# A change to a kernel

A Trainium2 kernel in raw Bass. Each change is traced through the code before it is run; then its result is given, and at the end why.

## The inputs

The reference program's inputs, by name, type and shape:

~~~text
x: float32 [2, 512, 128]
ctx_1024: float32 [2, 77, 128]
g_xattn: float32 [4]
g_ffn: float32 [4]
L0_xattn_Wq: float32 [128, 128]
L0_xattn_Wk: float32 [128, 128]
L0_xattn_Wv: float32 [128, 128]
L0_xattn_Wp: float32 [128, 128]
L0_xattn_focusing_factor: float32 []
L0_ffn_norm_weight: float32 [128]
L0_ffn_router_weight: float32 [16, 128]
L0_ffn_router_bias: float32 [16]
L0_ffn_fc1_weight: float32 [16, 512, 128]
L0_ffn_fc1_bias: float32 [16, 512]
L0_ffn_fc2_weight: float32 [16, 128, 512]
L0_ffn_fc2_bias: float32 [16, 128]
L1_xattn_Wq: float32 [128, 128]
L1_xattn_Wk: float32 [128, 128]
L1_xattn_Wv: float32 [128, 128]
L1_xattn_Wo: float32 [128, 128]
L1_xattn_pre_g: float32 [128]
L1_xattn_pre_b: float32 [128]
L1_xattn_ln_g: float32 [128]
L1_xattn_ln_b: float32 [128]
L1_ffn_Wq: float32 [128, 128]
L1_ffn_bq: float32 [128]
L1_ffn_Wk: float32 [128, 128]
L1_ffn_bk: float32 [128]
L1_ffn_Wv: float32 [128, 128]
L1_ffn_bv: float32 [128]
L1_ffn_Wo: float32 [128, 128]
L1_ffn_bo: float32 [128]
L1_ffn_Wg: float32 [128, 8]
L1_ffn_bg: float32 [8]
L1_ffn_W1: float32 [8, 128, 512]
L1_ffn_b1: float32 [8, 512]
L1_ffn_W2: float32 [8, 512, 128]
L1_ffn_b2: float32 [8, 128]
L1_ffn_g1: float32 [128]
L1_ffn_be1: float32 [128]
L1_ffn_g2: float32 [128]
L1_ffn_be2: float32 [128]
L2_xattn_W_q: float32 [128, 128]
L2_xattn_W_k: float32 [128, 128]
L2_xattn_W_v: float32 [128, 128]
L2_xattn_W_o: float32 [128, 128]
L2_xattn_b_o: float32 [128]
L2_ffn_router_w: float32 [128, 9]
L2_ffn_router_b: float32 [9]
L2_ffn_w1: float32 [8, 128, 512]
L2_ffn_w2: float32 [8, 512, 128]
L3_xattn_ln_gamma: float32 [128]
L3_xattn_ln_beta: float32 [128]
L3_xattn_w_q: float32 [128, 1024]
L3_xattn_w_kv: float32 [128, 2048]
L3_xattn_w_out: float32 [1024, 128]
L3_xattn_b_out: float32 [128]
L3_xattn_gate: float32 [1]
L3_ffn_w_router: float32 [128, 8]
L3_ffn_w1: float32 [8, 128, 512]
L3_ffn_b1: float32 [8, 512]
L3_ffn_w2: float32 [8, 512, 128]
L3_ffn_b2: float32 [8, 128]
~~~

## The kernel

This version passes the check below. Parts that the changes do not touch are left out, as marked.

~~~python
from contextlib import ExitStack
import numpy as np
import concourse.bass as bass
from concourse import mybir
F32 = mybir.dt.float32
BF16 = mybir.dt.bfloat16
ALU = mybir.AluOpType
ACT = mybir.ActivationFunctionType
AX = mybir.AxisListType
P = 128
D = 128
B = 2
N = 512
T = B * N
NT = T // P
# ... lines 16 to 31 left out
W_PARTS = [("ctxT", B * C), ("L0_WqT", D), ("L0_WkT", D), ("L0_WvT", D), ("L0_WpT", D), ("L0_routerT", E0),
# ... lines 33 to 36 left out
           ("pre_g", 1), ("pre_b", 1), ("L3_gamma", 1), ("L3_beta", 1),
# ... lines 38 to 55 left out
def shape_constants():
    c = np.zeros((P, C_COLS), np.float32)
# ... lines 58 to 60 left out
    p = np.arange(P)
    put("ident", np.eye(P))
    put("mask16", p[:, None] // 8 == np.arange(16)[None])
    put("mask8", p[:, None] // 16 == np.arange(8)[None])
    put("mask2", p[:, None] // 64 == np.arange(2)[None])
    put("blocks", p[:, None] // 8 == p[None] // 8)
    put("order8", np.tile(7 - np.arange(8), (P, 1)))
    put("order9", np.tile(8 - np.arange(9), (P, 1)))
    inv = 1.0 / 10000.0 ** (np.arange(0, 8, 2, dtype=np.float32) / np.float32(8))
    freqs = np.arange(N, dtype=np.float32)[:, None] * inv.astype(np.float32)[None]
    emb = np.concatenate([freqs, freqs], -1).astype(np.float32)
    sign = np.where(np.arange(8) < 4, -1.0, 1.0)
    put("cos", np.repeat(np.cos(emb).T, 16, 0))
    put("sin", np.repeat((np.sin(emb) * sign).T, 16, 0))
    put("iota", np.tile(1 + np.arange(SLOTS), (P, 1)))
    slot_expert = np.arange(T) // SLOTS
    put("diag", np.tile(np.arange(E0)[:, None] == slot_expert[None], (3, 1)))
    sel = np.zeros((E0, PAIRS, P))
# ... lines 79 to 83 left out
def build(nc, wpack, rpack, cpack, ones_in, ctx_rows, x_in, up0, up, b_l0, b2_l1, b2_l3, scratch, out):
    with ExitStack() as ctx:
# ... lines 86 to 88 left out
        def sem(name):
            if name not in sems:
                sems[name] = ctx.enter_context(nc.semaphore(name))
            return sems[name]
# ... lines 93 to 100 left out
        XH = sb("XH", [P, NT, D])
        HTR = sb("HTR", [P, T])
# ... lines 103 to 129 left out
        PS = ctx.enter_context(nc.psum_tensor("PS", [P, 8, 512], F32))
        def w(name, a=0, b=None):
            at, n = W_AT[name]
            return Wt[:, at + a:at + (n if b is None else b)]
# ... lines 134 to 167 left out
        HS = XH[:, 0:HT, :].rearrange("p t d -> p (t d)")
        HST = XH[:, HT:NT, :].rearrange("p t d -> p (t d)")
        YP = big(P, PAIRS * 3 * D, BF16).rearrange("p (q i d) -> p q i d", q=PAIRS, i=3)
        def cross_buffers(at, tiles_at, k, heads, chunks):
# ... lines 172 to 174 left out
            raw = [big(P, chunks * B * C).rearrange("p (c b k) -> p c b k", c=chunks, b=B) for _ in range(2)]
# ... lines 176 to 187 left out
            qc = big(P, chunks * T).rearrange("p (b c n) -> p b c n", b=B, c=chunks)
# ... lines 189 to 200 left out
        big_at[0] = 0
        HB = [big(P, FC * N).rearrange("p (c n) -> p c n", c=FC) for _ in range(2)]
        IDB = sb("IDB", [P, P], BF16)
        MX = [sb(f"MX{i}", [P, HT, 4]) for i in range(2)]
        MLEFT = sb("MLEFT", [P, HT, 4])
        MTS = sb("MTS", [12, 2, N], BF16)
        MT = [MTS[:, i, :] for i in range(2)]
        FS = sb("FS", [P, 3, 12])
        MPB = sb("MPB", [P, HT, 3, 4], BF16)
        def bc(ap, n, axis):
            a = ap.unsqueeze(axis)
            shape = list(a.shape)
            shape[axis] = n
            return a.to_broadcast(shape)
        def half(b):
            return slice(HT * b, HT * b + HT)
        def cols(b):
            return slice(N * b, N * b + N)
        def tiles(bank):
            return PS[:, bank, :].rearrange("p (t d) -> p t d", t=HT)
        def expert_ready(eng, n):
            eng.wait_ge(sem(f"expert_loaded{n % RING}"), 16 * (n // RING + 1))
        def inputs_ready(eng):
            for name in ("x_loaded", "consts_loaded", "weights_loaded"):
                eng.wait_ge(sem(name), 16)
            eng.wait_ge(sem("rows_loaded"), 16 * 2)
        def rest_ready(eng):
            eng.wait_ge(sem("rest_loaded"), 16 * 5)
        MOE_ORDER = [(e, 0) for e in range(6)] + [(0, 1), (1, 1), (2, 1), (6, 0), (7, 0)] + [(e, 1) for e in range(3, E)]
        BIAS_AT, PREPARE_AT, VW_AT, NEXT_AT = 4, 5, 9, 14
        HALF_DONE = MOE_ORDER.index((E - 1, 0))
        VALUES_AT = 4
        QK_BANKS = ((0, 2), (6, 0))
        def MAX_AHEAD(g, p):
# ... lines 235 to 245 stand in the diff
            def do(self, ins):
                ins.then_inc(self.s, 1)
                self.n += 1
                self.eng.wait_ge(self.s, self.n)
            def settle(self, name):
                self.told[name] = self.told.get(name, 0) + 1
                self.eng.wait_ge(sem(name), self.told[name])
            def mark(self, ins):
                ins.then_inc(self.s, 1)
                self.n += 1
                return self.n
            def until(self, count):
                self.eng.wait_ge(self.s, count)
        block = ctx.enter_context(nc.Block())
        @block.sync
        def _(sp):
            sp.dma_start(X[:, :, :], x_in).then_inc(sem("x_loaded"), 16)
            sp.dma_start(Ct[:, 0:C_FIRST], cpack[:, 0:C_FIRST]).then_inc(sem("consts_loaded"), 16)
            sp.dma_start(Wt[:, 0:W_FIRST], wpack[:, 0:W_FIRST]).then_inc(sem("weights_loaded"), 16)
            sp.dma_start(CX[:, :, :], ctx_rows).then_inc(sem("rows_loaded"), 16)
            sp.dma_start(Rt[:, :], rpack.to_broadcast([P, R_COLS])).then_inc(sem("rows_loaded"), 16)
            sp.dma_start(B0[:, :], b_l0).then_inc(sem("rest_loaded"), 16)
            sp.dma_start(B2[:, 0, :], b2_l1).then_inc(sem("rest_loaded"), 16)
            sp.dma_start(B2[:, 1, :], b2_l3).then_inc(sem("rest_loaded"), 16)
            sp.dma_start(Ct[:, C_FIRST:], cpack[:, C_FIRST:]).then_inc(sem("rest_loaded"), 16)
            sp.dma_start(Wt[:, W_FIRST:], wpack[:, W_FIRST:]).then_inc(sem("rest_loaded"), 16)
            def load_experts(lo, hi):
                for n in range(lo, hi):
                    if n >= RING:
                        sp.wait_ge(sem("expert_used"), n - RING + 1)
                    src = up0[n] if n < E0 else up[n - E0]
                    sp.dma_start(RINGW[:, n % RING, :], src).then_inc(sem(f"expert_loaded{n % RING}"), 16)
            load_experts(0, E0 + RING)
            sp.wait_ge(sem("qk_pieces"), 1)
# ... lines 280 to 304 left out
        def _(pool):
# ... lines 306 to 310 left out
            norms = [0]
            def ln(b, double=False):
                norms[0] += 1
                pool.wait_ge(sem("ln_var"), norms[0])
# ... lines 315 to 326 left out
            pool.wait_ge(sem("ctx_var"), 1)
            inv_root(SM[0:C, 40:42], SM[0:C, 32:36].rearrange("p (b v) -> p b v", v=2)[:, :, 1], C, B)\
                .then_inc(sem("ctx_rstd"), 1)
            for b in range(B):
                ln(b, True)
            pool.wait_ge(sem("xn_ready"), 2)
            st.do(nc.gpsimd.tensor_copy(XP[:, :, 0, :], XH[:, :, :]))
            st.do(nc.gpsimd.tensor_tensor(ACC[:, :, :], XH[:, :, :], XP[:, :, 0, :], ALU.subtract))
            st.do(nc.gpsimd.tensor_copy(XP[:, :, 1, :], ACC[:, :, :]))
            st.do(nc.gpsimd.tensor_tensor(ACC[:, :, :], ACC[:, :, :], XP[:, :, 1, :], ALU.subtract))
            nc.gpsimd.tensor_copy(XP[:, :, 2, :], ACC[:, :, :]).then_inc(sem("xp_ready"), 1)
            def cross_setup(k, heads, chunks):
                x = CROSS[k]
                for vt in x["vt"]:
                    st.do(nc.gpsimd.memset(vt, 0.0))
                for ch in range(chunks):
                    hs = slice(2 * ch, 2 * ch + 2) if chunks > 1 else slice(0, heads)
                    n = hs.stop - hs.start
                    mask = c({2: "mask2", 8: "mask8", 16: "mask16"}[n])
                    pool.wait_ge(sem(f"kv{k}_raw"), ch // 3 + 1)
                    for b in range(B):
                        ins = nc.gpsimd.tensor_tensor(x["kt"][:, b, hs, :], bc(x["raw"][0][:, ch, b, :], n, 1), bc(mask, C, 2), ALU.mult)
                        units = [(hs.start // 8, hs)] if n == 2 else [(u, slice(8 * u, 8 * u + 8)) for u in range(heads // 8)]
                        for u, part in units:
                            m = part.stop - part.start
                            at = (part.start - 8 * u) * C
                            dst = x["vt"][ch % len(x["vt"])][:, b, u, at:at + m * C].rearrange("p (h k) -> p h k", h=m)
                            ins = nc.gpsimd.tensor_tensor(dst, bc(x["raw"][1][:, ch, b, :], m, 1),
                                                          bc(mask[:, part.start - hs.start:part.stop - hs.start], C, 2), ALU.mult)
                ins.then_inc(sem(f"kv{k}_masked"), 1)
            def cross_units(k, heads):
                x = CROSS[k]
                ln(1, k != 2)
                for u in range(NT * heads // 8):
# ... lines 361 to 367 stand in the diff
            def pads(k):
                for n, s in enumerate(CROSS[k]["sc"]):
                    ins = nc.gpsimd.memset(s[:, UK:UW], 0.0)
                ins.then_inc(sem("pads_ready"), 1)
            cross_setup(1, 8, 1)
            ln(0, True)
            pads(1)
            cross_units(1, 8)
            for n in (3, 4):
                for b in range(B):
                    ln(b)
            pool.wait_ge(sem("k_turned"), 1)
            for i in range(3):
                ins = nc.gpsimd.tensor_copy(PIE[3 + i][:, cols(1)], KR)
                if i < 2:
                    st.do(ins)
                    st.do(nc.gpsimd.tensor_tensor(KR, KR, PIE[3 + i][:, cols(1)], ALU.subtract))
            ins.then_inc(sem("k_pieces"), 1)
            for g in range(8):
                pool.wait_ge(sem("max_done"), 8 * g + 8)
                if g:
                    pool.wait_ge(sem("max_turned"), g)
                m = MX[g % 2]
                st.do(nc.gpsimd.tensor_copy(MPB[:, :, 0, :], m[:, :, :]))
                st.do(nc.gpsimd.tensor_tensor(MLEFT[:, :, :], m[:, :, :], MPB[:, :, 0, :], ALU.subtract))
                st.do(nc.gpsimd.tensor_copy(MPB[:, :, 1, :], MLEFT[:, :, :]))
                st.do(nc.gpsimd.tensor_tensor(MLEFT[:, :, :], MLEFT[:, :, :], MPB[:, :, 1, :], ALU.subtract))
                nc.gpsimd.tensor_copy(MPB[:, :, 2, :], MLEFT[:, :, :]).then_inc(sem("max_pieces"), 1)
            for b in range(B):
                ln(b)
            cross_setup(2, 16, 1)
            pads(2)
            for n in range(2):
                ln(0)
# ... lines 402 to 409 left out
        def _(act):
# ... lines 411 to 416 left out
            def transposed(b, dst, scale=None, bias=None, bank=None):
                turns[0] += 1
                act.wait_ge(sem("tp_done"), turns[0])
                src = PS[:, 6 + b if bank is None else bank, :]
                if scale is None:
                    ins = nc.scalar.activation(dst[:, cols(b)], src, ACT.Copy)
                else:
                    ins = nc.scalar.activation(dst[:, cols(b)], src, ACT.Identity, bias=bias, scale=scale)
                ins.then_inc(sem("tr_ready"), 1)
            def cross_raw(k, r, chunks):
                x = CROSS[k]
                lo, hi = 3 * r, min(3 * r + 3, chunks)
                act.wait_ge(sem(f"kv{k}_done"), r + 1)
                for i in range(2):
                    src = PS[:, 6 + i, 0:(hi - lo) * B * C].rearrange("p (c b k) -> p c b k", c=hi - lo, b=B)
                    ins = nc.scalar.activation(x["raw"][i][:, lo:hi, :, :], src, ACT.Copy)
                ins.then_inc(sem(f"kv{k}_raw"), 1)
            def cross_vw(k, n, units):
                x = CROSS[k]
                b, u = n // units, n % units
                act.wait_ge(sem(f"vw{k}_done"), n + 1)
                nc.scalar.activation(x["vw"][:, b, u, 0:3, :], PS[:, 6, 0:3 * D].rearrange("p (i d) -> p i d", i=3), ACT.Copy)
                nc.scalar.activation(x["vw"][:, b, u, 3:5, :], PS[:, 7, 0:2 * D].rearrange("p (i d) -> p i d", i=2),
                                     ACT.Copy).then_inc(sem(f"vw{k}_ready"), 1)
            def cross_tiles(k, heads, chunks, scale, turn_in):
                x = CROSS[k]
                units = NT * heads // 8
                def q_out(j, bank):
                    act.wait_ge(sem(f"q{k}_done"), j + 1)
                    nc.scalar.activation(x["qc"][:, j // chunks, j % chunks, :], PS[:, bank, :], ACT.Copy, scale=scale)\
                        .then_inc(sem(f"q{k}_ready"), 1)
                turn_in(0)
                for j in range(chunks):
                    q_out(j, j)
                for s in range(units + 3):
                    if s < units:
                        act.wait_ge(sem(f"s{k}_shifted"), s + 1)
                        a = x["sc"][s % 4]
                        nc.scalar.activation(a[:, 0:4 * C], a[:, 0:4 * C], ACT.Exp)
                        if s >= 4:
                            act.wait_ge(sem(f"p{k}_normed"), s - 3)
                        for h in range(4, 8):
                            e = a[:, h * C:(h + 1) * C]
                            raw = e if k == 1 else PS[:, 2 * (s % 2) + 1, (h - 4) * C:(h - 3) * C]
# ... lines 461 to 472 stand in the diff
                            act.wait_ge(sem(f"pv{k}_done"), u - 2)
                        for n, (lo, hi) in enumerate(((0, 3), (3, 5))):
# ... lines 475 to 480 stand in the diff
                nc.scalar.activation(t1, t2, ACT.Ln, bias=SM[0:rows, 63:64]).then_inc(sem("focus_ln"), 1)
            def focus_exp(fi, rows, groups):
                t1, t2 = FT[fi]
                act.wait_ge(sem("focus_max"), fi + 1)
                for g in range(groups):
                    ins = nc.scalar.activation(t2[:, g * D:(g + 1) * D], t1[:, g * D:(g + 1) * D], ACT.Exp,
                                               bias=FS[0:rows, fi, 4 + g:5 + g], accum_out=FS[0:rows, fi, 8 + g:9 + g])
                ins.then_inc(sem("focus_exp"), 1)
            for b in range(B):
                transposed(b, HTR)
            for f in (focus_ln, focus_exp):
                f(0, C, B)
                for b in range(B):
                    f(1 + b, P, HT)
            for b in range(B):
                transposed(b, QT)
            for b in range(B):
                transposed(b, YT)
            rest_ready(act)
            for b in range(B):
                transposed(b, HTR)
                act.wait_ge(sem("l0_logits"), b + 1)
                nc.scalar.activation(LG[:, cols(b)], PS[0:E0, b, :], ACT.Identity, bias=B0[:, F + D:F + D + 1])\
                    .then_inc(sem("l0_logits_ready"), 1)
            def router_exp(k, n):
                act.wait_ge(sem("router_shifted"), k + 1)
                nc.scalar.activation(GM[:, :, 0:n], GL[:, :, 0:n], ACT.Exp).then_inc(sem("router_exp"), 1)
            act.wait_ge(sem("ctx_turned"), 1)
            nc.scalar.activation(CTXN[:, :], PS[:, 5, 0:B * C], ACT.Identity, bias=w("pre_b"), scale=w("pre_g"))\
                .then_inc(sem("ctxn_ready"), 1)
            router_exp(0, E0)
            cross_raw(1, 0, 1)
            for n in range(2):
                act.wait_ge(sem("gathered"), n + 1)
                nc.scalar.activation(XET[:, cols(n)], PS[:, 4 + n, :], ACT.Copy).then_inc(sem("gathered_ready"), 1)
            def slots_out(q):
                act.wait_ge(sem("slots_turned"), q + 1)
                nc.scalar.activation(S0T[:, q, :], PS[:, 4 + q % 2, :].bitcast(BF16), ACT.Copy)\
                    .then_inc(sem("slots_turned_ready"), 1)
            for q in range(PAIRS):
                act.wait_ge(sem("l0_hidden"), q + 1)
                nc.scalar.activation(HS, PS[:, q % 2, :], ACT.Gelu).then_inc(sem("l0_gelu"), 1)
                act.wait_ge(sem("l0_hidden_turned"), q + 1)
                nc.scalar.activation(HST, PS[:, 2, :], ACT.Copy).then_inc(sem("l0_hidden_ready"), 1)
                if q:
                    slots_out(q - 1)
                if 0 <= q - VALUES_AT - 1 < B:
                    cross_vw(1, q - VALUES_AT - 1, 1)
            slots_out(PAIRS - 1)
            def moe(k, func, b1, second):
                for i in range(2 * E):
                    g = 16 * (k - 1) + i
                    for ch in range(FC):
                        act.wait_ge(sem("moe_hidden"), 4 * g + ch + 1)
                        if g >= 2:
                            act.wait_ge(sem("moe_out"), g - 1)
                        e = MOE_ORDER[i][0]
                        col = b1[:, e * FC + ch:e * FC + ch + 1] if b1 is not None else 0.0
                        nc.scalar.activation(HB[g % 2][:, ch, :], PS[:, ch, :], func, bias=col)\
                            .then_inc(sem("moe_gelu"), 1)
                    if i == BIAS_AT and second is not None:
                        for b in range(B):
                            act.wait_ge(sem("comb_turned"), 2 * second + b + 1)
                            nc.scalar.activation(COMBT[0:E, cols(b)], PS[0:E, 6 + b, :], ACT.Copy)\
                                .then_inc(sem("combt_ready"), 1)
                    if i == 1:
                        transposed(1, HTR)
                        router_exp(k, E + 1 if k == 2 else E)
                    if k < 3:
                        chunks = 1 if k == 1 else 8
                        if 0 <= i - PREPARE_AT - 1 < (chunks + 2) // 3:
                            cross_raw(k + 1, i - PREPARE_AT - 1, chunks)
                        if 0 <= i - VW_AT - 1 < 4:
                            cross_vw(k + 1, i - VW_AT - 1, 2)
            cross_tiles(1, 8, 1, 1.0 / np.sqrt(128.0), lambda b: transposed(b, HTR, w("pre_g"), w("pre_b")))
            for b in range(B):
                transposed(b, YT)
                act.wait_ge(sem("l1_wo"), b + 1)
                nc.scalar.activation(ACC[:, half(b), :], tiles(b), ACT.Gelu).then_inc(sem("l1_wo_gelu"), 1)
            for b in range(B):
                transposed(b, HTR)
            def max_rows(g):
                act.wait_ge(sem("max_turned"), g + 1)
                if g >= 2:
                    act.wait_ge(sem(f"max_stacked{g % 2}"), 16 * (g // 2))
                nc.scalar.activation(MT[g % 2], PS[0:12, 7, 0:256].bitcast(BF16), ACT.Copy).then_inc(sem("max_rows"), 1)
            def heads_copy(g):
                act.wait_ge(sem("pv_done"), 4 * g + 4)
                if g:
                    act.wait_ge(sem("heads_turned"), g)
                nc.scalar.activation(OT[:, :], PS[:, 6, :], ACT.Copy).then_inc(sem("heads_copied"), 1)
            max_rows(0)
            for g in range(8):
                for i in range(16):
                    idx = 16 * g + i
                    act.wait_ge(sem("scores"), idx + 1)
                    if idx >= 8:
                        act.wait_ge(sem("pv_done"), (idx - 8) // 4 + 1)
                    nc.scalar.activation(PR[idx % 8], PS[:, 4 + idx % 2, :], ACT.Exp, scale=1.0 / np.sqrt(8.0))\
                        .then_inc(sem("probs"), 1)
                    if i == 3 and g:
                        heads_copy(g - 1)
                    if (g, i) == (6, 4):
                        transposed(0, HTR, bank=2)
                    if (g, i) == (7, 8):
                        transposed(0, HTR, bank=3)
                    if i == (7 if g else 12) and g <= 6:
                        max_rows(g + 1)
            heads_copy(7)
            transposed(1, HTR)
            moe(1, ACT.Gelu, w("L1_b1"), 0)
            cross_tiles(2, 16, 1, 1.0 / np.sqrt(8.0), lambda b: transposed(b, HTR))
            moe(2, ACT.Gelu, None, None)
            cross_tiles(3, 16, 8, 64.0 ** -0.5, lambda b: transposed(b, HTR, w("L3_gamma"), w("L3_beta")))
            moe(3, ACT.Gelu_apprx_tanh, w("L3_b1"), 1)
        @block.vector
        def _(dve):
            v = nc.vector
            st = Steps(dve, sem("dve_step"))
            st.do(v.memset(SM[:, 63:64], 1e-6))
            dve.wait_ge(sem("x_loaded"), 16)
            norms = [0]
            def ln_stats(b, src):
                h = range(HT * b, HT * b + HT)
                norms[0] += 1
                for t in h:
                    ins = v.bn_stats(ST6[:, t, :], src[:, t, :])
                st.do(ins)
                for t in h:
                    ins = v.bn_aggr(MV[:, t, :], ST6[:, t, :])
                ins.then_inc(sem("ln_var"), 1)
                st.settle("ln_var")
            def ln_apply(b, src):
                dve.wait_ge(sem("ln_rstd"), norms[0])
                for t in range(HT * b, HT * b + HT):
                    ins = v.tensor_scalar(XH[:, t, :], src[:, t, :], MV[:, t, 0:1], RS[:, t, 0:1],
                                          ALU.subtract, ALU.mult)
                return ins
            def ln(b, src):
                ln_stats(b, src)
                return ln_apply(b, src)
            def gain(b, name, name2):
                st.do(v.tensor_tensor(XH[:, half(b), :], XH[:, half(b), :], bc(r(name), HT, 1), ALU.mult))
                return v.tensor_tensor(XH[:, half(b), :], XH[:, half(b), :], bc(r(name2), HT, 1), ALU.add)
            def keep_largest(dst, val, rows, groups, n, order, keep):
                flat = groups * n
                R, S, G0, G1_ = (a[0:rows, :].bitcast(BF16)[:, k * N:k * N + flat].rearrange("p (i g) -> p i g", i=n)
                                 for a in (RK, RG) for k in range(2))
                vt = val.rearrange("p g i -> p i g")
                added = st.mark(v.tensor_copy(R, bc(order, groups, 2)))
                taken = st.mark(v.memset(S, 0.0))
                compared = {}
# ... lines 633 to 657 left out
            for b in range(B):
                ln(b, X).then_inc(sem("xh_ready"), 1)
                st.settle("xh_ready")
# ... lines 661 to 734 left out
            for b in range(B):
# ... lines 736 to 738 left out
                v.tensor_tensor(XH[:, half(b), :], XH[:, half(b), :], bc(r("norm_weight"), HT, 1), ALU.mult)\
# ... lines 740 to 794 left out
            def next_apply(b):
                ln_apply(b, X).then_inc(sem("xh_ready"), 1)
                st.settle("xh_ready")
# ... lines 798 to 803 left out
            def cross_tiles(k, heads, tail, before):
                x = CROSS[k]
                per = heads // 8
                units = NT * per
                for s in range(units + 6):
                    if s >= 6 and (s - 5) % per == 0:
                        t = (s - 5) // per - 1
                        dve.wait_ge(sem(f"pv{k}_done"), per * (t + 1))
                        tail(t, PS[:, 7, 0:D])
                    if s < units:
                        a = x["sc"][s % 4][:, 0:UK].rearrange("p (n h k) -> p n h k", n=2, k=C)
                        raw = PS[:, 2 * (s % 2):2 * (s % 2) + 2, 0:4 * C].rearrange("p n (h k) -> p n h k", k=C)
                        ntop = NTOP[:, s % 2, :].rearrange("p (n h) -> p n h", h=4)
                        dve.wait_ge(sem(f"s{k}_done"), s + 1)
                        if s >= 4:
                            dve.wait_ge(sem(f"p{k}_turned"), 2 * (s - 3))
                        if k == 1:
                            st.do(v.tensor_scalar(a, raw, 1e4, -1e4, ALU.min, ALU.max))
                            raw = a
                        st.do(v.tensor_reduce(ntop, raw, AX.X, ALU.max, negate=True))
                        v.tensor_tensor(a[:, 0], raw[:, 0], bc(ntop[:, 0], C, 2), ALU.add).then_inc(sem(f"s{k}_shifted"), 1)
                        st.settle(f"s{k}_shifted")
                    if 1 <= s <= units:
                        u = s - 1
                        a = x["sc"][u % 4][:, 0:UK].rearrange("p (h k) -> p h k", k=C)
                        dve.wait_ge(sem(f"s{k}_exp"), u + 1)
                        if u >= 4:
                            dve.wait_ge(sem(f"p{k}_normed"), u - 3)
                        st.do(v.tensor_reduce(REC[:, u % 4, 0:4], a[:, 0:4, :], AX.X, ALU.add))
                        v.reciprocal(REC[:, u % 4, :], REC[:, u % 4, :]).then_inc(sem(f"sum{k}_ready"), 1)
                        st.settle(f"sum{k}_ready")
                    if s < len(before):
                        before[s](1)
                    if k == 1 and s == units + 1:
                        ln_stats(0, Y)
                    if k == 1 and s == units + 3:
                        st.do(ln_apply(0, Y))
                    if k == 1 and s == units + 4:
                        gain(0, "ln_g", "ln_b").then_inc(sem("xh_ready"), 1)
                        st.settle("xh_ready")
                    if k > 1 and s == HALF_STEP:
                        ln_stats(0, X)
                    if k > 1 and s == HALF_STEP + 1:
                        next_apply(0)
            def top2(k, n):
# ... lines 849 to 857 left out
                if k == 1:
                    ins = v.tensor_copy(ACC[:, :, :], XH[:, :, :])
                elif k == 2:
                    ins = v.tensor_tensor(ACC[:, :, :], XH[:, :, :], bc(GC[:, :, E], D, 2), ALU.mult)
# ... lines 862 to 892 left out
            cross_tiles(1, 8, keep_o, [level0_out, next_apply])
            def level1_residual(b):
                dve.wait_ge(sem("l1_wo_gelu"), b + 1)
                st.do(v.tensor_tensor(Y[:, half(b), :], ACC[:, half(b), :], XH[:, half(b), :], ALU.add))
# ... lines 897 to 900 left out
            gain(1, "ln_g", "ln_b").then_inc(sem("xh_ready"), 1)
            st.settle("xh_ready")
            ln_stats(0, X)
            st.do(v.memset(VS[:, half(0), :, :], 0.0))
            ln_apply(0, X).then_inc(sem("xh_ready"), 1)
            st.settle("xh_ready")
            dve.wait_ge(sem("xh_ready"), 6)
# ... lines 908 to 910 left out
            ln_apply(1, X).then_inc(sem("xh_ready"), 1)
            st.settle("xh_ready")
# ... lines 913 to 952 left out
            def attention_residual(b):
                dve.wait_ge(sem("l1f_o"), b + 1)
                st.do(v.tensor_tensor(TMP[:, :].rearrange("p (t d) -> p t d", t=HT), tiles(5 * b), bc(r("bo"), HT, 1), ALU.add))
                st.do(v.tensor_tensor(Y[:, half(b), :], TMP[:, :].rearrange("p (t d) -> p t d", t=HT), XH[:, half(b), :], ALU.add))
                st.do(ln(b, Y))
                gain(b, "g1", "be1").then_inc(sem("xh_ready"), 1)
                st.settle("xh_ready")
# ... lines 960 to 978 left out
            def out_add(b):
                add_to_x(b, XH[:, half(b), :], 5)
# ... lines 981 to 987 left out
            cross_tiles(2, 16, tail2, [out_stats, out_norm, out_add, next_apply])
            ln_stats(1, X)
            next_apply(1)
            dve.wait_ge(sem("xh_ready"), 14)
# ... lines 992 to 1001 left out
            cross_tiles(3, 16, tail3, [level2_out, next_apply])
# ... lines 1003 to 1011 left out
        def _(pe):
# ... lines 1013 to 1015 left out
            def turn(m, b, src, ready, value, bank=None):
                turns[m, b] = len(turns) + 1
                pe.wait_ge(sem(ready), value)
                for j in range(HT):
                    ins = tp(PS[:, 6 + b if bank is None else bank, j * P:(j + 1) * P], src[:, HT * b + j, :], ident)
                ins.then_inc(sem("tp_done"), 1)
            def turned(m, b):
                pe.wait_ge(sem("tr_ready"), turns[m, b])
            def tile_of(a, b, j):
                return a[:, (HT * b + j) * P:(HT * b + j + 1) * P]
            def cross_kv(k, r, chunks, wk, wv, keys):
                lo, hi = 3 * r, min(3 * r + 3, chunks)
# ... lines 1028 to 1034 left out
            def cross_vw(k, n, units, wo):
# ... lines 1036 to 1040 left out
                else:
                    pe.wait_ge(sem(f"vw{k}_ready"), n)
# ... lines 1043 to 1053 left out
            def cross_tiles(k, heads, chunks, wq, tm, norms):
                x = CROSS[k]
                per = heads // 8
                units = NT * per
                def query(j, bank):
                    mm(PS[:, bank, :], wq[:, (j % chunks) * D:(j % chunks + 1) * D], HTR[:, cols(j // chunks)],
                       start=True, stop=True).then_inc(sem(f"q{k}_done"), 1)
                if k == 1:
                    pe.wait_ge(sem("vw1_ready"), B)
                    turn(tm, 0, XH, "xh_ready", norms + 1)
                turned(tm, 0)
                if k > 1:
                    pe.wait_ge(sem("moe_summed"), 16 * (k - 1))
                for j in range(chunks):
                    query(j, j)
                pe.wait_ge(sem(f"q{k}_ready"), chunks)
                pe.wait_ge(sem(f"vw{k}_ready"), B * per)
                pe.wait_ge(sem("pads_ready"), k)
                for s in range(units + 5):
                    if s < units:
                        t, hh = s // per, s % per
                        b, j = t // HT, t % HT
                        if b:
                            pe.wait_ge(sem(f"q{k}_ready"), B * chunks)
                        if s >= 2:
                            pe.wait_ge(sem(f"s{k}_exp"), s - 1)
                        for n in range(2):
                            h0 = 8 * hh + 4 * n
                            if chunks == 1:
                                ins = mm(PS[:, 2 * (s % 2) + n, 0:4 * C], x["qc"][:, b, 0, j * P:(j + 1) * P],
                                         x["kt"][:, b, h0:h0 + 4, :].rearrange("p h k -> p (h k)"), start=True, stop=True)
                                continue
                            for m in range(2):
                                ins = mm(PS[:, 2 * (s % 2) + n, m * 2 * C:(m + 1) * 2 * C],
                                         x["qc"][:, b, h0 // 2 + m, j * P:(j + 1) * P],
# ... lines 1089 to 1108 stand in the diff
                            ins = mm(PS[:, 7, 0:D], x["pt"][u % 3][:, i * P:(i + 1) * P], x["vw"][:, t // HT, hh, i, :],
                                     start=(hh == 0 and i == 0), stop=(hh == per - 1 and i == UB - 1))
                        ins.then_inc(sem(f"pv{k}_done"), 1)
                    if 3 <= s < units + 3:
                        u = s - 3
                        pe.wait_ge(sem(f"p{k}_normed"), u + 1)
                        for i in range(UB):
                            n = i // 3
                            if u and i in (0, 3):
                                pe.wait_ge(sem(f"pt{k}_ready"), 2 * (u - 1) + n + 1)
# ... lines 1119 to 1124 stand in the diff
                ins = mm(PS[0:C, 1, b * D:(b + 1) * D], ct, w("L0_WvT"), start=True, stop=True)
            ins.then_inc(sem("l0_kv"), 1)
            for b in range(B):
                turn(0, b, XH, "xh_ready", b + 1)
            for b in range(B):
                turned(0, b)
                for j in range(HT):
                    ins = mm(PS[:, 4 + b, j * P:(j + 1) * P], tile_of(HTR, b, j), w("L0_WqT"), start=True, stop=True)
                ins.then_inc(sem("l0_q"), 1)
            pe.wait_ge(sem("l0_k_ready"), 1)
            for b in range(B):
                mm(PS[:, 2 + b, 0:D + 1], KF[:, b, :], VA[:, b, 0:D + 1], start=True, stop=True).then_inc(sem("l0_sums"), 1)
            for b in range(B):
                turn(1, b, QF, "qf_ready", b + 1)
            for b in range(B):
                turned(1, b)
                pe.wait_ge(sem("l0_state_ready"), 2)
                for j in range(HT):
                    ins = mm(PS[:, 2 * b + j // 2, (j % 2) * 256:(j % 2) * 256 + D + 16], tile_of(QT, b, j), KVM[:, b, :],
                             start=True, stop=True)
                ins.then_inc(sem("l0_y"), 1)
            for b in range(B):
                turn(2, b, Y, "y_ready", b + 1)
            for b in range(B):
                turned(2, b)
                for j in range(HT):
                    ins = mm(PS[:, 4 + b, j * P:(j + 1) * P], tile_of(YT, b, j), w("L0_WpT"), start=True, stop=True)
                ins.then_inc(sem("l0_o"), 1)
            rest_ready(pe)
            for b in range(B):
                turn(3, b, XH, "xn_ready", b + 1)
            for b in range(B):
                turned(3, b)
                mm(PS[0:E0, b, :], w("L0_routerT"), HTR[:, cols(b)], start=True, stop=True).then_inc(sem("l0_logits"), 1)
# ... lines 1159 to 1239 left out
            def moe(k, router_w, n, second, norms, next_m, next_norm):
                m = {1: 8, 2: 10, 3: 12}[k]
                def logits(b):
                    turned(m, b)
                    for t in range(HT * b, HT * b + HT):
                        ins = mm(PS[:, 6, t * 16:t * 16 + n], HTR[:, t * P:(t + 1) * P], router_w, start=True, stop=True)
                    return ins
                logits(0)
                def hidden(i):
# ... lines 1249 to 1252 left out
                    for ch in range(FC):
                        if g >= 1:
                            pe.wait_ge(sem("moe_gelu"), 4 * (g - 1) + ch + 1)
                        mm(PS[:, ch, :], RINGW[:, slot, ch * P:(ch + 1) * P], HTR[:, cols(b)], start=True, stop=True)\
                            .then_inc(sem("moe_hidden"), 1)
                hidden(0)
                for i in range(2 * E):
# ... lines 1260 to 1273 left out
                    if i == 0:
                        turn(m, 1, XH, "xh_ready", norms)
# ... lines 1276 to 1290 left out
                    if k < 3:
                        chunks = 1 if k == 1 else 8
                        if i == PREPARE_AT and second is not None:
                            pe.wait_ge(sem("bias_added"), 2)
                        if 0 <= i - PREPARE_AT < (chunks + 2) // 3:
                            wk, wv = (("L2x_Wk", "L2x_Wv"), ("L3x_wk", "L3x_wv"))[k - 1]
                            cross_kv(k + 1, i - PREPARE_AT, chunks, w(wk), w(wv), w("ctxT"))
                        if 0 <= i - VW_AT < 4:
                            cross_vw(k + 1, i - VW_AT, 2, w(("L2x_Wo", "L3x_wout")[k - 1]))
                        if i == NEXT_AT:
                            pe.wait_ge(sem(f"vw{k + 1}_ready"), 4)
                            turn(next_m, 0, XH, "xh_ready", next_norm)
            cross_tiles(1, 8, 1, w("L1x_Wq"), 4, 2)
            for b in range(B):
                turn(5, b, XH, "xh_ready", 4 + b + 1)
                turned(5, b)
# ... lines 1307 to 1309 left out
            for b in range(B):
                turn(6, b, XH, "xh_ready", 6 + b + 1)
                turned(6, b)
                for which, names in enumerate((("L1f_Wq", "L1f_WqR"), ("L1f_Wk", "L1f_WkR"))):
                    if b and which:
                        pe.wait_ge(sem("qk_pieces"), 1)
                    for n, name in enumerate(names):
                        ins = mm(PS[:, QK_BANKS[b][which] + n, :], w(name), HTR[:, cols(b)], start=True, stop=True)
                    ins.then_inc(sem("qk_done"), 1)
                for j in range(HT):
                    ins = mm(PS[:, 4 + b, j * D:(j + 1) * D], tile_of(HTR, b, j), w("L1f_Wv"), start=True, stop=True)
# ... lines 1321 to 1377 left out
            def attention_out(b):
                turned(7, b)
                for j in range(HT):
                    ins = mm(PS[:, 5 * b, j * D:(j + 1) * D], tile_of(HTR, b, j), w("L1f_Wo"), start=True, stop=True)
# ... lines 1382 to 1385 left out
            for g in range(8):
                for p in range(8):
# ... lines 1388 to 1398 left out
                    if (g, p) == (6, 1):
                        pe.wait_ge(sem("max_done"), 64)
                        turn(7, 0, Y, "heads_ready", 4, bank=2)
                    if (g, p) == (6, 3):
                        attention_out(0)
                    if (g, p) == (7, 3):
                        turn(8, 0, XH, "xh_ready", 9, bank=3)
            values(7, 3)
            turn_heads(7)
            turn(7, 1, Y, "heads_ready", 8)
            attention_out(1)
            moe(1, w("L1f_Wg"), E, 0, 10, 9, 11)
            cross_tiles(2, 16, 1, w("L2x_Wq"), 9, 10)
            moe(2, w("L2f_router"), E + 1, None, 14, 11, 15)
            cross_tiles(3, 16, 8, w("L3x_wq"), 11, 14)
            moe(3, w("L3f_router"), E, 1, 18, None, None)
def kernel(**inputs):
    import concourse.bacc as bacc
    from concourse.bass_utils import run_bass_kernel_spmd as run
    a = {n: np.asarray(x) for n, x in inputs.items()}
    turn = np.array([8 * (i // 8) + (i % 8 + 4) % 8 for i in range(D)])
    order = np.array([8 * (i % 16) + i // 16 for i in range(D)])
# ... lines 1421 to 1424 left out
    parts = {
# ... lines 1426 to 1428 left out
        "L1f_Wq": a["L1_ffn_Wq"][:, order], "L1f_WqR": a["L1_ffn_Wq"][:, turn[order]], "L1f_Wk": a["L1_ffn_Wk"][:, order],
        "L1f_WkR": a["L1_ffn_Wk"][:, turn[order]], "L1f_Wv": a["L1_ffn_Wv"], "L1f_Wo": a["L1_ffn_Wo"], "L1f_Wg": a["L1_ffn_Wg"],
# ... lines 1431 to 1434 left out
        "pre_g": col(a["L1_xattn_pre_g"]), "pre_b": col(a["L1_xattn_pre_b"]),
        "L3_gamma": col(a["L3_xattn_ln_gamma"]), "L3_beta": col(a["L3_xattn_ln_beta"]),
        "bq": col(a["L1_ffn_bq"][order]), "bqR": col(a["L1_ffn_bq"][turn[order]]),
        "bk": col(a["L1_ffn_bk"][order]), "bkR": col(a["L1_ffn_bk"][turn[order]]),
# ... lines 1439 to 1448 left out
    def experts(w1, w2):
        n = w1.shape[0]
        second = w2.reshape(n, FC, P, D).transpose(0, 2, 1, 3).reshape(n, P, FC * D)
        return np.concatenate([w1, second], 2)
    arrays = {
        "wpack": np.concatenate([parts[n] for n, _ in W_PARTS], 1),
        "rpack": np.concatenate([rows[n] for n, _ in R_PARTS])[None],
        "cpack": shape_constants(),
        "ones": np.full((3, 16 * T // 2), 0x3F803F80, np.uint32).view(np.float32),
# ... lines 1458 to 1460 left out
        "up": np.concatenate([experts(a["L1_ffn_W1"], a["L1_ffn_W2"]), experts(a["L2_ffn_w1"], a["L2_ffn_w2"]),
                              experts(a["L3_ffn_w1"], a["L3_ffn_w2"])]),
        "b_l0": np.concatenate([a["L0_ffn_fc1_bias"], a["L0_ffn_fc2_bias"], a["L0_ffn_router_bias"][:, None]], 1),
# ... lines 1464 to 1466 left out
    arrays = {n: np.ascontiguousarray(x) for n, x in arrays.items()}
# ... lines 1468 to 1474 left out
~~~

## The check

Each version is built for the chip and then run in the instruction-level simulator with its race detector on. The run must end, and the outputs must be finite and agree with the reference within bounds. A version can fail by a data race, a semaphore race, a deadlock, NaN or inf, wrong values, a read of memory that it has not written, or a refusal by the build. The simulator fills memory that was never written with NaN and refuses most reads of bytes that still belong to an earlier tile.

## Change 1, to the kernel above

~~~diff
--- before.py
+++ after.py
@@ -235,11 +235,13 @@
             if g == 0:
                 return [(1 + p // 4, (2 * p + n) % 8) for n in range(2)]
             return [(g + 2, p)] if g < 6 else []
-        TURN_STEP = {1: 1, 2: 3, 3: 1}
+        TURN_STEP = {1: 2, 2: 4, 3: 2}
         HALF_STEP = 13
         def second_queries(k, s, chunks):
             n = s - TURN_STEP[k] - 1
             return range(max(2 * n, 0), min(2 * n + 2, chunks)) if n < 3 else range(min(n + 3, chunks), min(n + 4, chunks))
+        def query_bank(s, n):
+            return 6 + n if s < 5 else 6
         class Steps:
             def __init__(self, eng, s):
                 self.eng, self.s, self.n, self.told = eng, s, 0, {}
@@ -361,7 +363,7 @@
                     pool.wait_ge(sem(f"sum{k}_ready"), u + 1)
                     s = x["sc"][u % 4][:, 0:UK].rearrange("p (h k) -> p h k", h=8)
                     nc.gpsimd.tensor_tensor(s, s, bc(REC[:, u % 4, :], C, 2), ALU.mult).then_inc(sem(f"p{k}_normed"), 1)
-                    if k == 2 and u == TURN_STEP[2] - 2:
+                    if k == 2 and u == 1:
                         ln(1)
                     if k > 1 and u == HALF_STEP - 1:
                         ln(0)
@@ -461,12 +463,6 @@
                             ins = nc.scalar.activation(e, raw, ACT.Exp, bias=NTOP[:, s % 2, h:h + 1],
                                                        accum_out=REC[:, s % 4, h:h + 1])
                         ins.then_inc(sem(f"s{k}_exp"), 1)
-                    if s == TURN_STEP[k]:
-                        turn_in(1)
-                    for n, j in enumerate(second_queries(k, s, chunks)):
-                        q_out(chunks + j, 6 + n)
-                    if k > 1 and s == HALF_STEP + 2:
-                        transposed(0, HTR)
                     if s >= 3:
                         u = s - 3
                         if u >= 3:
@@ -475,6 +471,12 @@
                             act.wait_ge(sem(f"p{k}_turned"), 2 * u + n + 1)
                             nc.scalar.activation(x["pt"][u % 3][:, lo * P:hi * P], PS[:, 4 + n, 0:(hi - lo) * P], ACT.Copy)\
                                 .then_inc(sem(f"pt{k}_ready"), 1)
+                    if s == TURN_STEP[k]:
+                        turn_in(1)
+                    for n, j in enumerate(second_queries(k, s, chunks)):
+                        q_out(chunks + j, query_bank(s, n))
+                    if k > 1 and s == HALF_STEP + 2:
+                        transposed(0, HTR)
             def focus_ln(fi, rows, groups):
                 t1, t2 = FT[fi]
                 act.wait_ge(sem("focus_abs"), fi + 1)
@@ -1089,20 +1091,12 @@
                                          x["kt"][:, b, h0 + 2 * m:h0 + 2 * m + 2, :].rearrange("p h k -> p (h k)"),
                                          start=True, stop=True)
                         ins.then_inc(sem(f"s{k}_done"), 1)
-                    if s == TURN_STEP[k]:
-                        turn(tm, 1, XH, "xh_ready", norms + 2)
-                    for n, j in enumerate(second_queries(k, s, chunks)):
-                        if j == 0:
-                            turned(tm, 1)
-                        else:
-                            pe.wait_ge(sem(f"q{k}_ready"), chunks + j)
-                        query(chunks + j, 6 + n)
-                    if k > 1 and s == HALF_STEP + 2:
-                        turn(tm + 1, 0, XH, "xh_ready", norms + 3)
                     if s >= 5:
                         u = s - 5
                         t, hh = u // per, u % per
                         pe.wait_ge(sem(f"pt{k}_ready"), 2 * u + 2)
+                        if u == 0 and chunks > 1:
+                            pe.wait_ge(sem(f"q{k}_ready"), chunks + 4)
                         if t and hh == 0:
                             pe.wait_ge(sem("o_read"), NT * (k - 1) + t)
                         for i in range(UB):
@@ -1119,6 +1113,16 @@
                             ins = tp(PS[:, 4 + n, (i - 3 * n) * P:(i - 3 * n + 1) * P], x["sc"][u % 4][:, i * P:(i + 1) * P], ident)
                             if i in (2, 4):
                                 ins.then_inc(sem(f"p{k}_turned"), 1)
+                    if s == TURN_STEP[k]:
+                        turn(tm, 1, XH, "xh_ready", norms + 2)
+                    for n, j in enumerate(second_queries(k, s, chunks)):
+                        if j == 0:
+                            turned(tm, 1)
+                        else:
+                            pe.wait_ge(sem(f"q{k}_ready"), chunks + j)
+                        query(chunks + j, query_bank(s, n))
+                    if k > 1 and s == HALF_STEP + 2:
+                        turn(tm + 1, 0, XH, "xh_ready", norms + 3)
             for b in range(B):
                 ct = w("ctxT")[:, b * C:(b + 1) * C]
                 mm(PS[0:C, 0, b * D:(b + 1) * D], ct, w("L0_WkT"), start=True, stop=True)
~~~

### Trace

1. The hunks in order.
 - `TURN_STEP` moves from 1/3/1 to 2/4/2 for k = 1/2/3. The new `query_bank(s, n)` gives bank 6+n for s < 5, else 6.
 - Pool: the literal `u == 1` replaces `TURN_STEP[2] - 2`.
 - ACT `cross_tiles`: `turn_in(1)`, `q_out` and the late `transposed(0, HTR)` go after the pt copies. They read banks 6 and 7.
 - PE: the turn, query and late-turn block goes from before the pv block to the end of the step. The pv block gains a `q{k}_ready` wait for `u == 0 and chunks > 1`.

2. Pool: the old expression was 3-2 = 1, so `u == 1` keeps `ln(1)` in the same place among the pool's waits. Closed.

3. `second_queries` for k=3 (8 chunks, TURN_STEP 2): s=3 gives j=0,1; s=4 gives 2,3; s=5 gives 4,5; s=6 gives 6; s=7 gives 7; s=8 gives none. For k=1 the one query falls at s=3, for k=2 at s=5. PE and ACT call the same functions, so their banks match: k=3 uses 6,7 at s=3 and s=4, then only 6.

4. k=3, s=5: do j=4 and j=5, both in bank 6, collide or hang? PE waits `chunks + j` = 13 before j=5, and ACT's `q_out` of j=4 raises the count to 13. ACT reaches it after the pt copies of u=2, which need PE's transposes of u=2; those precede the queries in PE's s=5. No cycle, and the bank is read before it is rewritten.

5. k=3, bank 7: pv of u=0 at s=5 writes `PS[:, 7, 0:D]`. Is j=3, also in bank 7, evacuated? The new wait is for 8+4 = 12, which counts j=0..3. ACT reaches j=3 at the end of its s=4, whose pt copies need only PE's s=4 transposes. Closed by `pe.wait_ge(sem(f"q{k}_ready"), chunks + 4)`. The turn at s=2 filled bank 7 and `turned(tm, 1)` at s=3 covers its read.

6. k=3 deadline: scores with b=1 start at s=8 (per=2, t=4) and wait for q_ready 16. The last query is at s=7 in both engines, so the count arrives.

7. k=1 (per=1): the turn into bank 7 is at s=2, and waits for xh_ready 4 from DVE's `next_apply(1)` at its s=1. At s=3 `turned(tm, 1)` precedes the query in bank 6. Scores at s=4 wait for q_ready 2, and ACT supplies it at the end of s=3. The first pv in bank 7 is at s=5, after `turned`. Closed.

8. k=2 (chunks=1, per=2): the turn is now at s=4. PE's s=4 ends with `turn(tm, 1, XH, "xh_ready", norms + 2)`, four transposes into `PS[:, 6 + b, ...]`, bank 7, all 512 columns. ACT's `turn_in(1)` at the end of its s=4 reads that whole bank into HTR. Does PE wait for that read before pv of u=0?
 PE's s=5 runs:
 - scores: t=2, b=0, so no q_ready wait; `pe.wait_ge(sem(f"s{k}_exp"), s - 1)` asks for 4, signalled in ACT's s=3.
 - pv, u=0: `pe.wait_ge(sem(f"pt{k}_ready"), 2 * u + 2)` asks for 2, the two pt copies of ACT's s=3.
 - the new wait: `chunks > 1` is false.
 - the `o_read` wait: t=0, skipped.
 - `mm(PS[:, 7, 0:D], ...)` with start=True.
 The only wait on the read, `turned(tm, 1)`, now stands at the end of s=5, before query j=0.

9. Could an earlier wait imply it? Exp of s=3 and the pt copies of u=0 both precede ACT's s=4. In s=4 ACT still has its exps and the pt copies of u=1 to do before `turn_in(1)`. The transposes of u=2, which wait for later pt values, come after pv in PE's s=5. Nothing orders the read before the write. In the former layout the turn at s=3 and `turned` at s=4 both preceded the first pv at s=5.

10. Consequence: pv overwrites columns 0:128 of bank 7 while ACT reads them, or before. The Trainium skill's PSUM page says two engines on one bank and quadrant at once raise a collision, and that software must guard the bank. Wrong HTR values for tile 4 could follow.

11. The late turn at s=15 uses bank 6. The last second query there is at s=7 (k=3) or s=5 (k=2), and the b=1 waits before s=15 cover their reads. ACT's `transposed(0, HTR)` stands at the matching place. Closed.

12. Forecast: no cycle was found, and k=1 and k=3 close. The k=2 pass leaves PE's first pv write to bank 7 unordered against ACT's read of the turned half. Wrong values are the secondary effect; the race detector should report the unordered pair first.

Verdict before the run: it fails with a data race (chance of passing: 4 in 100).

### Result

The version failed with a data race.

~~~text
PsumBankConflict: PSUM bank conflict (core 0): Activation READ(PS) and the earlier PE WRITE(PS) both use PSUM bank 7, partitions 0-31, and nothing orders them: the earlier instruction is PE instruction #1570 and engine Activation is only synchronized with PE instructions through #1563.
Prior Instruction I-6823 :  PE Matmult out=[dt.float32@PS_set+3584:[[4096, 128], [1, 128]]] in=[dt.float32@BIG_set+14976:[[22528, 128], [1, 128]], dt.float32@BIG_set+20096:[[22528, 128], [1, 128]]] start_tensor_calc=False stop_tensor_calc=False tile_size=(128, 128) tile_position=(0, 0)  update:S[pv2_done]++1
Current Instruction I-1510 : ACT Activation wait:S[tp_done]>=20 out=[dt.float32@HTR_set+512:[[1024, 128], [1, 512]]] in=[dt.float32@PS_set+3584:[[4096, 128], [1, 512]], 0, 1, 0] func=ActivationFunctionType.Copy  update:S[tr_ready]++1
~~~

## Trying a fix

Step 8 found this fault. PE #1570, updating `pv2_done`, is the write to bank 7 for u=0; ACT's read, waiting for `tp_done` 20, is `turn_in(1)`, synchronized only through #1563. The new `TURN_STEP[2]` = 4 needs `turned(tm, 1)` before that first pv.

~~~diff
--- before.py
+++ after.py
@@ -1096,4 +1096,6 @@
                         t, hh = u // per, u % per
                         pe.wait_ge(sem(f"pt{k}_ready"), 2 * u + 2)
+                        if u == 0:
+                            turned(tm, 1)
                         if u == 0 and chunks > 1:
                             pe.wait_ge(sem(f"q{k}_ready"), chunks + 4)
~~~

The wait holds the first pv until ACT has read the turned half. ACT reaches that read in its s=4, whose inputs come from PE's s=4 or earlier, so no cycle appears. For k=1 and k=3 the same count was already awaited at s=3. The remaining risk is a fault in k=3, which the run had not yet reached; its bank 6 and 7 waits hold on recount. Chance of passing: 91 in 100.

The patched version passed the check.

The pass confirms that waiting for ACT's read before the first pv removes the reported pair, and that no k=3 fault follows in the simulator; the patched version was not run on a chip. It cures the fault. For k=2 it gives up the overlap of that pv with ACT's step 4; for k=1 and k=3 the wait is already met. `TURN_STEP[2]` = 3, which was not run, would by the same reading also order the pair, but takes back one of the change's three turn steps.

## Why change 1 failed

The deciding rule is in the message and the Trainium skill's PSUM page: engines sharing a bank and quadrant need ordering, whichever columns they touch. Before the change, k=2's turn stood in step 3 and `turned(tm, 1)` in step 4, so PE had already waited for ACT's read when the pv of step 5 began. A run on a chip could go wrong too, by a collision or by overwritten columns 0:128; none was made.

The trace in hindsight. The forecast was right. Step 8 decided it: it followed PE's step 5 wait by wait to the write of bank 7, and step 9 showed that no earlier wait implied ACT's read. Recounted, the deciding steps 8 and 9 hold. The result settles steps 8 and 9 for k=2. The pass of the patched version, which leaves the turns and the query banks where the change put them, supports the closures of k=1 and k=3 in the simulator, those of bank 7 in steps 5 and 7 included. Step 10's wrong values for tile 4 were not observed, since the check stopped at the race. No deciding step rested on left-out lines.

To carry over. When a producer is moved later in a software-pipelined loop, and its consumer wait moves with it, recheck for every parameter set that this wait, or another that implies it, still precedes the next write to the same buffer (in PSUM, to the same bank and quadrant); a guard conditioned on one set (`chunks > 1`) leaves the others to be traced.
